# A change to a kernel

A Trainium2 kernel in raw Bass. Each change is traced through the code before it is run; then its result is given, and at the end why.

## The inputs

From the reference program:

~~~python
kernel_name = 'mk_adaln_d2_jaxref_r4_3f2461'
~~~

The reference program's inputs, by name, type and shape:

~~~text
L0_attn_query: float32 [8, 512, 256]
L0_attn_W_Q: float32 [16, 256, 1]
L0_attn_W_K: float32 [16, 256, 1]
L0_attn_W_V: float32 [16, 256, 64]
L0_attn_W_O: float32 [256, 64, 16]
L0_ffn_router_w: float32 [256, 4]
L0_ffn_router_b: float32 [4]
L0_ffn_w1: float32 [4, 256, 1024]
L0_ffn_w3: float32 [4, 256, 1024]
L0_ffn_w2: float32 [4, 1024, 256]
L0_c: float32 [8, 256]
L0_wmod: float32 [256, 1536]
L1_attn_w_qkvw: float32 [256, 1024]
L1_attn_w_out: float32 [256, 256]
L1_ffn_Wr: float32 [256, 8]
L1_ffn_br: float32 [8]
L1_ffn_W1: float32 [8, 256, 1024]
L1_ffn_W2: float32 [8, 1024, 256]
L1_c: float32 [8, 256]
L1_wmod: float32 [256, 1536]
~~~

## The kernel

This version passes the check below. Parts that the changes do not touch are left out, as marked.

~~~python
import math
import concourse.bass as bass
from concourse import mybir
fp32 = mybir.dt.float32
i32 = mybir.dt.int32
f16 = mybir.dt.float16
ALU = mybir.AluOpType
ACT = mybir.ActivationFunctionType
AX = mybir.AxisListType
B, S, D = 8, 512, 256
T = B * S
NT = T // 128
PI = math.pi
BIGW = 39680
class Sem:
    def __init__(self, sem):
        self.sem, self.n = sem, 0
    def up(self, by):
        self.n += by
        return (self, self.n)
class Queue:
    def __init__(self, name):
        self.name, self.items, self.done, self.seen = name, [], None, {}
    def wait(self, *tokens):
        most = {}
        def collect(ts):
            for t in ts:
                if isinstance(t, list):
                    collect(t)
                elif t is not None:
                    most[t[0]] = max(most.get(t[0], 0), t[1])
        collect(tokens)
        for sem, n in most.items():
            if self.seen.get(sem, 0) < n:
                self.seen[sem] = n
                self.items.append(lambda e, s=sem.sem, n=n: e.wait_ge(s, n))
    def __call__(self, f, *after, mark=True):
        self.wait(*after)
        if not mark:
            self.items.append(f)
            return None
        t = self.done.up(1)
        self.items.append(lambda e, f=f, s=t[0].sem: f(e).then_inc(s, 1))
        return t
    def dma(self, sem, out, in_, *after):
        self.wait(*after)
        t = sem.up(16)
        self.items.append(lambda e: e.dma_start(out, in_).then_inc(sem.sem, 16))
        return t
    def scatter(self, sem, out, idx, in_, *after):
        self.wait(*after)
        t = sem.up(16)
        self.items.append(lambda e: e.indirect_dma_start(
            out, bass.IndirectOffsetOnAxis(idx, 0), in_, None).then_inc(sem.sem, 16))
        return t
    def gather(self, sem, out, in_, idx, *after):
        self.wait(*after)
        t = sem.up(16)
        self.items.append(lambda e: e.indirect_dma_start(
            out, None, in_, bass.IndirectOffsetOnAxis(idx, 0)).then_inc(sem.sem, 16))
        return t
    def play(self, e):
        for f in self.items:
            f(e)
class Ring:
    def __init__(self, bufs):
        self.bufs, self.free, self.i = bufs, [[] for _ in bufs], -1
    def next(self):
        self.i = (self.i + 1) % len(self.bufs)
        free, self.free[self.i] = self.free[self.i], []
        return self.bufs[self.i], free, self.free[self.i]
def program(nc, x_in, wqk_in, wv_in, wo_in, rw_in, rb_in, w1_in, w3_in, w2_in, c0_in, m0_in,
# ... lines 73 to 75 left out
    with ctx:
        def sb(name, shape, dt=fp32):
            return ctx.enter_context(nc.sbuf_tensor(name, shape, dt))
        def sem(name):
            return Sem(ctx.enter_context(nc.semaphore(name)))
        X = sb("X", [128, NT, D])
        BIG = sb("BIG", [128, BIGW])
# ... lines 83 to 85 left out
        tri = sb("tri", [128, 128], f16)
        atri = sb("atri", [128, 128], f16)
        stri = sb("stri", [128, 128], f16)
        ones = sb("ones", [128, 128], f16)
        sel = sb("sel", [8, 8, 128])
        MOD = sb("MOD", [8, 2, 6 * D])
        modT = sb("modT", [128, 2, 4, 8])
# ... lines 93 to 99 left out
        ps = [ctx.enter_context(nc.psum_tensor(f"ps{i}", [128, 512], fp32)) for i in range(8)]
        def dram(name, shape, dt=fp32):
            return nc.dram_tensor(name, shape, dt, kind="Internal").ap()
        def shaped(v, shape):
            if len(shape) == 1:
                return v
            names = "abcdef"[:len(shape)]
            return v.rearrange(f"p ({' '.join(names)}) -> p {' '.join(names)}",
                               **{k: s for k, s in zip(names[1:], shape[1:])})
        def view(off, *shape, dt=None, parts=128):
            n = math.prod(shape)
            words = n // 2 if dt == f16 else n
            assert off + words <= BIGW, (off, shape)
            v = BIG[0:parts, off:off + words]
            return shaped(v.bitcast(dt) if dt is not None else v, shape)
        class Area:
            def __init__(self, start):
                self.at = start
            def __call__(self, *shape, dt=None, parts=128):
                v = view(self.at, *shape, dt=dt, parts=parts)
                n = math.prod(shape)
                self.at += (n + 1) // 2 if dt == f16 else n
                return v
            def ring(self, n, *shape, dt=None):
                return Ring([self(*shape, dt=dt) for _ in range(n)])
            def pair(self, *shape):
                return self(*shape, dt=f16), self(*shape, dt=f16)
            def pairs(self, n, *shape):
                return Ring([self.pair(*shape) for _ in range(n)])
        pe, dve, act, pool, sp = (Queue(n) for n in ("pe", "dve", "act", "pool", "sp"))
        def phase_sems(n):
            for q in (pe, dve, act, pool):
                q.done = sem(f"{q.name}_{n}")
        def now(*queues):
            return [(q.done, q.done.n) for q in (queues or (pe, dve, act, pool)) if q.done.n]
        def mm(out, lhsT, rhs, start, stop, *after, mark=False):
            return pe(lambda e: e.matmul(out, lhsT, rhs, start=start, stop=stop, skip_group_check=True),
                      *after, mark=mark)
        def mm3(out, lhs, rhs, start, stop, *after, mark=False):
            mm(out, lhs[0], rhs[0], start, False, *after)
            mm(out, lhs[0], rhs[1], False, False)
            return mm(out, lhs[1], rhs[0], False, stop, mark=mark)
        def tp(out, in_, *after, mark=False, n=128):
            return pe(lambda e: e.transpose(out, in_, ident[0:n, 0:n]), *after, mark=mark)
        def tp16(out, in_, *after, mark=False):
            return pe(lambda e: e.transpose(out, in_, ident16[:, :]), *after, mark=mark)
        def copy(q, out, in_, *after):
            if q is act:
                return act(lambda e: e.activation(out, in_, ACT.Copy), *after)
            return q(lambda e: e.tensor_copy(out, in_), *after)
        def tt(q, out, a, b, op, *after):
            return q(lambda e: e.tensor_tensor(out, a, b, op), *after)
        def split(pair, src, q_lo, *after):
            h = copy(act, pair[0], src, *after)
            return [h, tt(q_lo, pair[1], src, pair[0], ALU.subtract, h)]
        def bank(i, *shape, dt=None):
            n = math.prod(shape)
            if dt == f16:
                return shaped(ps[i][:, 0:n // 2].bitcast(f16), shape)
            return shaped(ps[i][:, 0:n], shape)
        def bc(ap, axis, n):
            a = ap.unsqueeze(axis)
            shape = list(a.shape)
            shape[axis] = n
            return a.broadcast_to(shape)
        def pipeline(n, stages, begin=0, end=None):
            steps = n + len(stages) - 1
            for t in range(begin, steps if end is None else min(end, steps)):
                for s in reversed(range(len(stages))):
                    if 0 <= t - s < n:
                        stages[s](t - s)
        phase_sems(0)
        l_x = [sem(f"l_x{i}") for i in range(4)]
        xt = []
        xv = x_in.rearrange("(t p) d -> p t d", p=128)
        l_c = sem("l_c")
        area = Area(22912)
        WM = area(2, 2, 6 * D)
        CS = area(2, D, parts=8)
        cT = area(2, 2, 8)
        GT = area(2, 2, D, parts=8)
        mod_end = area.at
        sp.dma(l_c, CS[:, 0, :], c0_in)
        sp.dma(l_c, CS[:, 1, :], c1_in)
        for i in range(4):
            xt.append(sp.dma(l_x[i], X[:, 8 * i:8 * i + 8, :], xv[:, 8 * i:8 * i + 8, :]))
            if i == 0:
                sp.dma(l_c, WM[:, 0], m0_in.rearrange("(k p) n -> p k n", p=128))
                t_c = sp.dma(l_c, WM[:, 1], m1_in.rearrange("(k p) n -> p k n", p=128))
        t = [pool(lambda e, a=a, v=v: e.memset(a, v)) for a, v in
             ((ident[:, :], 0.0), (tri[:, :], 1.0), (stri[:, :], 1.0), (atri[:, :], 1.0),
              (ones[:, :], 1.0), (sel[:, :, :], 0.0), (half_pi[:, :], PI / 2))]
        def affine(ap, cmp, fill, base, pattern, cm, *after):
            return pool(lambda e: e.affine_select(out=ap, in_=ap, compare_op=cmp, fill=fill, base=base,
                                                  pattern=pattern, channel_multiplier=cm), *after)
        def iota(ap, pattern, base=0, cm=0, *after):
            return pool(lambda e: e.iota(ap, pattern, base=base, channel_multiplier=cm,
                                         allow_small_or_imprecise_dtypes=True), *after)
        t_id = affine(ident[:, :], ALU.not_equal, 1.0, 0, [[-1, 128]], 1, t[0])
        t_tri = affine(tri[:, :], ALU.is_ge, 0.0, 0, [[1, 128]], -1, t[1])
        t_stri = affine(stri[:, :], ALU.is_ge, 0.0, -1, [[1, 128]], -1, t[2])
        t_atri = affine(atri[:, :], ALU.is_ge, 0.0, -1, [[-1, 128]], 1, t[3])
        t_sel = affine(sel[:, :, :], ALU.not_equal, 1.0, 0, [[-1, 8], [0, 128]], 1, t[5])
        t_id16 = copy(pool, ident16[:, :], ident[:, :], t_id)
        iota(pcol[:, :], [[0, 1]], 0, 1)
        iota(iota_p[:, :], [[1, 128]])
        t_iota = iota(tile_no[:, :, :], [[NT, 2], [1, NT]], 1)
        t_ones, t_hp = t[4], t[6]
        t_silu = act(lambda e: e.activation(CS, CS, ACT.Silu), t_c)
        pT = bank(0, 2, 2, 8)
        for l in range(2):
            for k in range(2):
                t_tp = tp(pT[:, l, k, :], CS[:, l, k * 128:(k + 1) * 128], t_silu, t_id, mark=True, n=8)
        t_cT = copy(dve, cT, pT, t_tp)
        t_prev = None
        modt = []
        for l in range(2):
            for j in range(3):
                for k in range(2):
                    t_m = mm(ps[1 + j][0:8, :], cT[:, l, k, :], WM[:, l, k, 512 * j:512 * j + 512],
                             k == 0, k == 1, t_cT, t_prev, mark=(k == 1))
            for j in range(3):
                t_prev = copy(dve, MOD[:, l, 512 * j:512 * j + 512], ps[1 + j][0:8, :], t_m)
            pc = bank(4 + l, 4, 8)
            for blk in range(4):
                for k in range(2):
                    t_m = mm(pc[:, blk, :], WM[:, l, k, 128 * blk:128 * blk + 128], cT[:, l, k, :],
                             k == 0, k == 1, mark=(k == 1))
            t_mt = copy(dve, modT[:, l, :, :], pc, t_m)
            t_mt = dve(lambda e, l=l: e.tensor_scalar(modT[:, l, 2:4, :], modT[:, l, 2:4, :], 1.0, None, ALU.add), t_mt)
            modt.append(t_mt)
        gview = MOD.rearrange("b l (u v d) -> b l u v d", u=2, v=3)[:, :, :, 2, :]
        cview = MOD.rearrange("b l (u v d) -> b l u v d", u=2, v=3)[:, :, :, 1, :]
        for l in range(2):
            g = gview[:, l]
            t1 = dve(lambda e, g=g, l=l: e.tensor_scalar(GT[:, l], g, -1.0, None, ALU.mult), t_prev)
            t1 = tt(dve, GT[:, l], GT[:, l], g, ALU.max, t1)
            t1 = dve(lambda e, g=g, l=l: e.tensor_scalar(GT[:, l], GT[:, l], 0.25, None, ALU.max), t1)
            t2 = dve(lambda e, g=g: e.tensor_scalar(g, g, 0.0, 2.0, ALU.is_ge, ALU.mult), t1)
            t2 = dve(lambda e, g=g, l=l: e.scalar_tensor_tensor(out=g, in0=g, scalar=-1.0, in1=GT[:, l],
                                                                op0=ALU.add, op1=ALU.mult), t2)
            t_mod = dve(lambda e, l=l: e.tensor_scalar(cview[:, l], cview[:, l], 1.0, None, ALU.add), t2)
        t_mod_done = now(pe, dve, act)
        bn_last = [None] * 4
        def tile_stats(i, *ready):
            r = i % 4
            a = dve(lambda e: e.bn_stats(bnst[:, r, :], X[:, i, :]), bn_last[r], *ready)
            bn_last[r] = dve(lambda e: e.bn_aggr(stat[:, i, :], bnst[:, r, :]), a)
            return bn_last[r]
        def rstd_of(i, j, *ready):
            a = dve(lambda e: e.tensor_scalar(rstd[:, i:j], stat[:, i:j, 1], 1e-5, None, ALU.add), *ready)
            a = act(lambda e: e.activation(rstd[:, i:j], rstd[:, i:j], ACT.Sqrt), a)
            return dve(lambda e: e.reciprocal(rstd[:, i:j], rstd[:, i:j]), a)
        def xnorm(dst, i, *after):
            return dve(lambda e: e.tensor_scalar(dst, X[:, i, :], stat[:, i, 0:1], rstd[:, i:i + 1],
                                                 ALU.subtract, ALU.mult), *after)
        def settled(i, y, t_rstd):
            a = tile_stats(i, y)
            if i % 8 == 7:
                t_rstd.append(rstd_of(i - 7, i + 1, a))
        def norm_T(l, place, rings, banks, t_stats, tiles, ends):
            xn_ring, v_ring = rings
            got = {}
            def first(n):
                xn, free, users = xn_ring.next()
                got[n] = xn, xnorm(xn, tiles[n], t_stats(tiles[n]), free), users
            def second(n):
                xn, a, users = got[n]
                bk, bfree, busers = banks.next()
                for k in range(2):
                    m = tp(bk[:, k * 128:(k + 1) * 128], xn[:, k * 128:(k + 1) * 128], a, bfree, mark=(k == 1))
                users.append(m)
                got[n] = bk, m, busers
            def third(n):
                bk, m, busers = got[n]
                b = tiles[n] // 4
                v, vfree, vusers = v_ring.next()
                for k in range(2):
                    a = act(lambda e, k=k: e.activation(
                        v[:, k, :], bk[:, k * 128:(k + 1) * 128], ACT.Identity,
                        bias=modT[:, l, k, b:b + 1], scale=modT[:, l, 2 + k, b:b + 1]), m, modt[l], vfree)
                busers.append(a)
                got[n] = v, a, vusers
            def fourth(n):
                v, a, vusers = got.pop(n)
                hi, lo, src = place(n, v)
                a = copy(act, hi, src, a)
                a = tt(pool, lo, src, hi, ALU.subtract, a)
                vusers.append(a)
                ends.append(a)
            return [first, second, third, fourth]
        def gates(l, which, bk, b, *after):
            return mm(bk[:, 0:256], sel[0:8, b, :], MOD[0:8, l, (2 + 3 * which) * D:(3 + 3 * which) * D],
                      True, True, t_mod, t_sel, *after, mark=True)
        def slab_list(l):
            E, ins = ((4, ((w1_in, 2), (w3_in, 2), (w2_in, 8))), (8, ((v1_in, 2), (v2_in, 8))))[l]
            return [(x, n, w[x].rearrange("(k p) n -> p k n", p=128), k) for x in range(E) for n, (w, k) in enumerate(ins)]
        WD = [dram("WD0", [128, 4 * 3 * 4096], f16), dram("WD1", [128, 8 * 2 * 4096], f16)]
        st_sem = [sem(f"l_st{i}") for i in range(2)]
        sv_sem = [sem(f"l_sv{i}") for i in range(2)]
        conv_n = [0]
        def converter(l, stage, halves, q_lo):
            nslab = (3, 2)[l]
            todo = [(*slab, hf) for slab in slab_list(l) for hf in range(2)]
            got = {}
            def load(c):
                x, n, src, k, hf = todo[c]
                st, free, users = stage.next()
                got[c] = st, sp.dma(st_sem[c % 2], shaped(st, (k // 2, 2048 // k)),
                                    src[:, hf * k // 2:(hf + 1) * k // 2, :], free), users
            def step(c):
                if c == 0:
                    load(0)
                if c + 1 < len(todo):
                    load(c + 1)
                x, n, src, k, hf = todo[c]
                st, a, users = got.pop(c)
                pr, pfree, pusers = halves.next()
                s_ = split(pr, st, q_lo, a, pfree)
                users.extend(s_)
                for m in range(2):
                    at = (x * 2 * nslab + m * nslab + n) * 2048 + hf * 1024
                    pusers.append(sp.dma(sv_sem[c % 2], WD[l][:, at:at + 1024], pr[m], s_))
            return [lambda c=c: step(c) for c in range(len(todo))]
        area = Area(0)
        hTh, hTl = area.pair(2, T)
        QC = area(NT, 32)
        QS = area(NT, 32)
        TH = area(NT, 32)
        DN = TH[:, 0:16, :].rearrange("p a b -> p (a b)").rearrange("p (t n) -> p t n", n=16)
        D2 = TH[:, 16:32, :].rearrange("p a b -> p (a b)").rearrange("p (t n) -> p t n", n=16)
        Wqk, Wv, Wo = area.pair(2, 32), area.pair(2, 1024), area.pair(8, D)
        stage = area.ring(2, 1024)
        halves = area.pairs(2, 1024)
        xnr, vr0 = area.ring(3, D), area.ring(2, 2, 128)
        GB = area(8, D)
        lap = area.at
        assert lap <= 22912, lap
        wst = view(mod_end, 4160)
        l_w = sem("l_w")
        t_lw = sp.dma(l_w, shaped(wst[:, 0:64], (2, 32)), wqk_in.rearrange("(k p) n -> p k n", p=128))
        t_lw = sp.dma(l_w, shaped(wst[:, 64:2112], (2, 1024)), wv_in.rearrange("(k p) n -> p k n", p=128))
        t_lw = sp.dma(l_w, shaped(wst[:, 2112:4160], (8, 256)), wo_in.rearrange("(k p) n -> p k n", p=128))
        ts = []
        for q4 in range(4):
            for i in range(8 * q4, 8 * q4 + 8):
                a = tile_stats(i, xt[i // 8])
            ts.append(rstd_of(8 * q4, 8 * q4 + 8, a))
        t_w = split([w.rearrange("p a b -> p (a b)") for w in Wqk], wst[:, 0:64], dve, t_lw)
        t_w += split([w.rearrange("p a b -> p (a b)") for w in Wv], wst[:, 64:2112], dve, t_lw)
        t_w += split([w.rearrange("p a b -> p (a b)") for w in Wo], wst[:, 2112:4160], dve, t_lw)
        tr = Ring([ps[6], ps[7]])
        t_hT = []
        stages = norm_T(0, lambda n, v: (hTh[:, :, n * 128:(n + 1) * 128], hTl[:, :, n * 128:(n + 1) * 128], v),
                        (xnr, vr0), tr, lambda i: ts[i // 8], range(NT), t_hT)
        qkp = [bank(i, 16, 32) for i in range(2)]
        t_qks = []
        def hT_of(i, k):
            return hTh[:, k, i * 128:(i + 1) * 128], hTl[:, k, i * 128:(i + 1) * 128]
        def qk_of(i):
            for k in range(2):
                m = mm3(qkp[i // 16][:, i % 16, :], hT_of(i, k), (Wqk[0][:, k, :], Wqk[1][:, k, :]),
                        k == 0, k == 1, t_hT[i], t_w, t_cT, mark=(k == 1))
            t_qks.append(m)
        pipeline(NT, stages + [lambda i: None, qk_of])
        t_qk = t_qks[-1]
        t_th = [act(lambda e, j=j: e.activation(TH[:, 16 * j:16 * j + 16, :], qkp[j], ACT.Tanh), t_qk) for j in range(2)]
        t_qc = act(lambda e: e.activation(QC, TH, ACT.Sin, bias=half_pi[:, 0:1], scale=PI / 4), t_th, t_hp)
        t_qs = act(lambda e: e.activation(QS, TH, ACT.Sin, scale=PI / 4), t_th)
        area = Area(lap)
        KVF = area.ring(2, 2, 1024)
        KVP = area.pairs(3, 2, 1024)
        cks = view(area.at, 2, 2, NT, 16, dt=f16)
        TM = area.ring(2, 2, 1024)
        HT = area.pairs(2, 8, 128)
        YG = Ring(xnr.bufs[0:2])
        area_b = area.at
        for j, src, tq in ((0, QC, t_qc), (1, QS, t_qs)):
            tk = split((cks[:, 0, j], cks[:, 1, j]), src[:, :, 16:32], dve, tq, t_mod_done, t_w)
            o = bank(2 + j, 8, 4, 16)
            for m in range(2):
                s4 = cks[:, m, j].rearrange("p (b c) n -> p b c n", c=4)
                mm(o, tri[:, :], s4, m == 0, False, tk, t_tri, t_ones)
                for back in range(1, 4):
                    for b in range(8):
                        end = m == 1 and back == 3 and b == 7
                        t_cum = mm(o[:, b, back:4, :], ones[:, :], s4[:, b, 0:4 - back, :], False, end, mark=end)
        cumc = bank(2, NT, 16)
        cums = bank(3, NT, 16)
        a = tt(dve, DN, QC[:, :, 0:16], cumc, ALU.mult, t_cum)
        b_ = tt(dve, D2, QS[:, :, 0:16], cums, ALU.mult, t_cum)
        a = dve(lambda e: e.scalar_tensor_tensor(out=DN, in0=DN, scalar=1e-6, in1=D2, op0=ALU.add, op1=ALU.add), a, b_)
        a = dve(lambda e: e.reciprocal(DN, DN), a)
        b_ = tt(dve, QC[:, :, 0:16], QC[:, :, 0:16], DN, ALU.mult, a)
        t_q = tt(dve, QS[:, :, 0:16], QS[:, :, 0:16], DN, ALU.mult, a)
        t_gb = None
        for b in range(8):
            g = gates(0, 0, ps[4], b, t_mod_done, t_gb)
            t_gb = copy(dve, GB[:, b, :], ps[4][:, 0:256], g)
        vr = Ring([ps[4], ps[5]])
        vr.free = [[t_gb], []]
        tr2 = tr
        acc_free = [t_q, b_]
        t_kv0 = now(pe, dve, act)
        def heads_of(ap, n=8):
            return ap.rearrange("p (h e) -> p h e", e=64)
        def l0_values(i):
            kvf, free, users = KVF.next()
            kvp, pfree, pusers = KVP.next()
            ends = []
            for hf in range(2):
                bk, bfree, busers = vr.next()
                for k in range(2):
                    a = mm3(bk[:, :], hT_of(i, k), [w[:, k, hf * 512:hf * 512 + 512] for w in Wv],
                            k == 0, k == 1, bfree, mark=(k == 1))
                for j, q in ((0, QC), (1, QS)):
                    cut = slice(hf * 512, hf * 512 + 512)
                    f = tt(dve, heads_of(kvf[:, j, cut]), heads_of(bk[:, :]),
                           bc(q[:, i, 16 + 8 * hf:24 + 8 * hf], 2, 64), ALU.mult, a, free, t_kv0)
                    busers.append(f)
                    s_ = split((kvp[0][:, j, cut], kvp[1][:, j, cut]), kvf[:, j, cut], pool, f, pfree)
                    users.extend(s_)
                    ends.extend(s_)
            return kvp, ends, pusers
        def l0_out(i, hd, t_hd, hd_users):
            ht, hfree, husers = HT.next()
            cp = []
            for q in range(2):
                bk, bfree, busers = tr2.next()
                for j in range(4):
                    a = tp(bk[:, j * 128:(j + 1) * 128], hd[:, (4 * q + j) * 128:(4 * q + j + 1) * 128], t_hd, bfree,
                           mark=(j == 3))
                hd_users.append(a)
                s_ = split([h[:, 4 * q:4 * q + 4, :] for h in ht], bk[:, :].rearrange("p (j n) -> p j n", j=4), dve, a, hfree)
                busers.extend(s_)
                cp.append(s_)
            return ht, cp, husers
        def l0_proj(i, ht, cp, husers):
            bk, bfree, busers = vr.next()
            for j in range(8):
                m = mm3(bk[:, 0:256], [h[:, j, :] for h in ht], [w[:, j, :] for w in Wo],
                        j == 0, j == 7, cp[j // 4], bfree, mark=(j == 7))
            husers.append(m)
            yg, yfree, yusers = YG.next()
            y = tt(dve, yg, bk[:, 0:256], GB[:, i // 4, :], ALU.mult, m, yfree)
            busers.append(y)
            y = tt(dve, X[:, i, :], X[:, i, :], yg, ALU.add, y)
            yusers.append(y)
            return y
        t_x = []
        late = None
        steps = converter(0, stage, halves, pool)
        vals = [l0_values(0), l0_values(1)]
        for i in range(NT):
            kv, ends, kusers = vals[i]
            first = i % 4 == 0
            for j in range(2):
                for hf in range(2):
                    for m2 in range(2):
                        end = j == 1 and hf == 1 and m2 == 1
                        m = mm(ps[2 * j + hf][:, :], tri[:, :], kv[m2][:, j, hf * 512:hf * 512 + 512],
                               first and m2 == 0, False, ends, acc_free, mark=end)
            tm, tfree, tusers = TM.next()
            reads = []
            for j, q in ((0, QC), (1, QS)):
                for hf in range(2):
                    reads.append(tt(dve, heads_of(tm[:, j, hf * 512:hf * 512 + 512]), heads_of(ps[2 * j + hf][:, :]),
                                    bc(q[:, i, 8 * hf:8 * hf + 8], 2, 64), ALU.mult, m, tfree))
            if late is not None:
                got = l0_out(*late)
            if i + 2 < NT:
                vals.append(l0_values(i + 2))
            acc_free = reads
            if i % 4 != 3:
                for j in range(2):
                    for hf in range(2):
                        for m2 in range(2):
                            end = j == 1 and hf == 1 and m2 == 1
                            m = mm(ps[2 * j + hf][:, :], atri[:, :], kv[m2][:, j, hf * 512:hf * 512 + 512], False, True,
                                   reads, t_atri, mark=end)
            kusers.append(m)
            t_hd = tt(dve, tm[:, 0], tm[:, 0], tm[:, 1], ALU.add, reads)
            if late is not None:
                settled(late[0], l0_proj(late[0], *got), t_x)
            late = (i, tm[:, 0], t_hd, tusers)
            if 2 <= i < 2 + len(steps):
                steps[i - 2]()
        got = l0_out(*late)
        settled(late[0], l0_proj(late[0], *got), t_x)
        t_conv = [[(s_, s_.n) for s_ in sv_sem]]
        def moe(l, E, CH, w_rt, b_rt, gated, ready, t_x, t_wd):
            NS = CH * NT + E - 1
            nslab = 3 if gated else 2
            span = 2 * nslab * 2048
            HB = dram(f"HB{l}", [T, 2 * D], f16)
            YT = dram(f"YT{l}", [(CH * NT + NS) * 128, D])
            area = Area(E * span // 2)
            SL = [area(NT) for c in range(CH)]
            GV = [area(NT) for c in range(CH)]
# ... lines 499 to 504 left out
            RW = area.pair(2, E)
            RB = area(E)
            sp.dma(l_r, RWf, w_rt.rearrange("(k p) n -> p k n", p=128), ready)
            t_r = sp.dma(l_r, RB, b_rt.unsqueeze(0).broadcast_to([128, E]), ready)
            t_rw = split([w.rearrange("p a b -> p (a b)") for w in RW], RWf.rearrange("p a b -> p (a b)"), dve, t_r, ready)
            LG = area(NT, E)
            HR = area.ring(4, D)
            HP = area.ring(3, 2, D, dt=f16)
            HTR = area.ring(2, 4, 128, dt=f16)
            HBv = HB.rearrange("(t p) d -> p t d", p=128)
            everything = now()
            trb = Ring([ps[6], ps[7]])
            trb.free = [list(everything) for _ in range(2)]
            scb = Ring([ps[4], ps[5]])
            scb.free = [list(everything) for _ in range(2)]
            lgp = bank(0, NT, E)
            l_hb = [sem(f"l_hb{l}_{i}") for i in range(3)]
            l_ew = sem(f"l_ew{l}")
            for x in range(E):
                t_w = sp.dma(l_ew, BIG16[:, x * span:(x + 1) * span], WD[l][:, x * span:(x + 1) * span], ready, t_wd)
            def rows_T(src, *after):
                bk, bfree, busers = trb.next()
                b16 = shaped(bk[:, 0:256].bitcast(f16), (4, 128))
                for k in range(4):
                    m = tp16(b16[:, k, :], src[:, k * 128:(k + 1) * 128], *after, bfree, mark=(k == 3))
                return b16, m, busers
            got, t_lg = {}, []
            def h_rows(i):
                b = i // 4
                if i % 4 == 0:
                    sc, sfree, susers = scb.next()
                    got["sc"] = sc, susers, mm(sc[:, :], sel[0:8, b, :], MOD[0:8, l, 3 * D:5 * D], True, True,
                                               t_mod, t_sel, sfree, mark=True)
                sc, susers, t_sc = got["sc"]
                h, hfree, husers = HR.next()
                a = xnorm(h, i, t_x[i // 8], hfree, ready)
                a = tt(dve, h, h, sc[:, 256:512], ALU.mult, a, t_sc)
                a = tt(dve, h, h, sc[:, 0:256], ALU.add, a)
                if i % 4 == 3:
                    susers.append(a)
                got[i] = h, a, husers
            def h_split(i):
                h, a, husers = got[i]
                hp, pfree, pusers = HP.next()
                s_ = split((hp[:, 0, :], hp[:, 1, :]), h, pool, a, pfree)
                husers.extend(s_)
                flat = hp.rearrange("p a b -> p (a b)")
                pusers.append(sp.dma(l_hb[i % 3], HBv[:, i, :], flat, s_))
                got[i] = flat, s_, pusers
            def h_turn(i):
                flat, s_, pusers = got[i]
                b16, m, busers = rows_T(flat, s_)
                pusers.append(m)
                got[i] = b16, m, busers
            def h_copy(i):
                b16, m, busers = got[i]
                ht, tfree, tusers = HTR.next()
                a = copy(act, ht, b16, m, tfree)
                busers.append(a)
                got[i] = ht, a, tusers
            def logits(i):
                ht, a, tusers = got.pop(i)
                for k in range(2):
                    m = mm3(lgp[:, i, :], (ht[:, k, :], ht[:, 2 + k, :]), [w[:, k, :] for w in RW], k == 0, k == 1,
                            a, t_rw, everything, mark=(k == 1))
                tusers.append(m)
                t_lg.append(m)
            pipeline(NT, [h_rows, h_split, h_turn, h_copy, logits])
            m = t_lg[-1]
            t_hb = [(s_, s_.n) for s_ in l_hb]
            cur = tt(dve, LG, lgp, bc(RB, 1, NT), ALU.add, m, t_r)
            late_words = area.at
            MX, W3, PR = area(NT), area(NT, E), area(NT, E)
            AL = area(NT, E, dt=f16)
            OH = [area(NT, E) for _ in range(CH)]
            dec = area(E)
            t_io = iota(dec, [[-1, E]], E, 0, ready)
            if CH == 2:
                cur = dve(lambda e: e.tensor_reduce(MX, LG, AX.X, ALU.max), cur)
                cur = tt(dve, PR, LG, bc(MX, 2, E), ALU.subtract, cur)
                cur = act(lambda e: e.activation(PR, PR, ACT.Exp), cur)
# ... lines 586 to 627 left out
            PS_ = area(NT, E)
# ... lines 629 to 638 left out
            if l:
                dve.wait(now(pe, act, pool), t_hb)
            cmp_ = lap(NS, E)
            cur = tt(dve, cmp_, bc(ends_, 1, NS), bc(it128, 2, E), ALU.is_le, cur, t_it)
# ... lines 643 to 647 left out
            G = 8
# ... lines 649 to 686 left out
            HIN = area.ring(3, 2 * D, dt=f16)
            HTT = area.ring(2, 4, 128, dt=f16)
            UP = area.ring(2, 1024)
            UPT = area.pairs(1 if l else 2, 8, 128)
            YO = area.ring(2, D)
# ... lines 692 to 702 left out
            def reg(j):
                def f(e):
                    regs.pop(j - 3, None)
                    regs[j] = e.value_load(ei[0:1, j:j + 1], min_val=0, max_val=(E - 1) * span)
                pe.wait(t_ei, t_w)
                pe.items.append(f)
            def mm_w(out, lhs, j, at, n, start, stop, *after, mark=False):
                for p, (m, w) in enumerate(((0, 0), (0, 1), (1, 0))):
                    r = pe(lambda e, m=m, w=w, p=p: e.matmul(
                        out, lhs[m], BIG16[:, bass.ds(regs[j] + (w * nslab * 2048 + at), n)],
                        start=start and p == 0, stop=stop and p == 2, skip_group_check=True),
                        *after, mark=mark and p == 2)
                return r
            def fetch(j):
                h, hfree, husers = HIN.next()
                return h, pool.gather(l_hi[j % 3], h, HB, gi[:, j:j + 1], t_gi, t_hb, hfree), husers
            def turn(j, h, a, husers):
                b16, m, busers = rows_T2(h, a)
                husers.append(m)
                ht, tfree, tusers = HTT.next()
                a = copy(act, ht, b16, m, tfree)
                busers.append(a)
                return ht, a, tusers
            def rows_T2(src, *after):
                bk, bfree, busers = trb.next()
                b16 = shaped(bk[:, 0:256].bitcast(f16), (4, 128))
                for k in range(4):
                    m = tp16(b16[:, k, :], src[:, k * 128:(k + 1) * 128], *after, bfree, mark=(k == 3))
                return b16, m, busers
# ... lines 732 to 762 left out
            def down(j, ut, cp, tusers):
                bk, bfree, busers = yb.next()
                for n in range(8):
                    m = mm_w(bk[:, 0:256], [h[:, n, :] for h in ut], j, (nslab - 1) * 2048 + 256 * n, 256, n == 0, n == 7,
                             cp[n // 4], bfree, mark=(n == 7))
                tusers.append(m)
                y, yfree, yusers = YO.next()
                a = copy(act, y, bk[:, 0:256], m, yfree)
                busers.append(a)
                yusers.append(pool.scatter(l_yo[j % 2], YT, yi[:, j:j + 1], y, a, t_yi))
# ... lines 773 to 801 left out
            YI = area.ring(3, CH, 4, D)
# ... lines 803 to 808 left out
            def rows_in(g):
                gk, gfree, gusers = gb.next()
                t_g = gates(l, 1, gk, g, gfree, everything)
                y4, yfree, yusers = YI.next()
                for c in range(CH):
                    t_y4 = sp.dma(l_yi[g % 3], y4[:, c], YTv[:, c, 4 * g:4 * g + 4, :], t_ys, yfree, everything)
                got[g] = gk, t_g, gusers, y4, t_y4, yusers
# ... lines 816 to 832 left out
            def stats_in(i):
                if l == 0:
                    settled(i, got.pop(i + 100), outs)
# ... lines 836 to 847 left out
        def finished(i, a):
            if i % 4 == 3:
                sp.dma(l_o, ov[:, i - 3:i + 1, :], X[:, i - 3:i + 1, :], a)
# ... lines 851 to 855 left out
        if phases >= 3:
# ... lines 857 to 860 left out
            QK = area.ring(2, 16, 256)
            PB = area.ring(3, 2, 16, 64)
            PV = area.ring(1, 2, 1024)
            ET = area.ring(2, 16, 16, 16)
            DF = area.ring(2, 2, 16, 16)
            SM = area.ring(4, 2, 16)
            RS = area.ring(1, 16, 16)
            OB = area.ring(2, 16, 64)
# ... lines 869 to 880 left out
            OW = dram("OW", [T * 4, 64])
# ... lines 882 to 886 left out
            def place(n, v):
                h0, b = 4 * (n // 4), n % 4
                def at(h_):
                    return h_.rearrange("p k (h b t) -> p k h b t", h=16, b=4)[:, :, h0:h0 + 4, b, :]
                return at(HFh), at(HFl), v.rearrange("p k (h t) -> p k h t", h=4)
            t_read = [None] * 16
            def norms(bh):
                ends = []
                tiles = [16 * bh + 4 * (n % 4) + n // 4 for n in range(16)]
                return ends, norm_T(1, place, (xnr, vr1), tr, lambda i: t_x[i // 8], tiles, ends)
# ... lines 897 to 942 left out
            def totals(et, a):
                bk, bfree, busers = eb.next()
                for k in range(16):
                    m = mm(bk[:, 0:256], ident[:, :], et[:, k].rearrange("p q f -> p (q f)"), k == 0, k == 15,
                           a, bfree, mark=(k == 15))
                return bk, m, busers
# ... lines 949 to 961 left out
            def rs4(ob):
                return ob.rearrange("p q (f d) -> p q f d", d=4)
# ... lines 964 to 969 left out
            N = 64
            def do_scores(s_):
                if s_ < N:
                    qk, free, t_cp, qusers = bufs[s_ // 8]
                    sc[s_] = scores(qk, t_cp, s_ % 8)
            def do_soft(s_):
                if s_ < N:
                    if s_ % 8 == 0:
                        chunk[s_ // 8] = ET.next()
                    et, efree, eusers = chunk[s_ // 8]
                    sf[s_] = soft(et, efree, s_ % 8, *sc.pop(s_))
# ... lines 981 to 984 left out
            for s_ in range(N):
# ... lines 986 to 990 left out
                if c < 7:
                    if c == 3 and q2 < 4:
                        if q2 == 0:
                            ends, stages = norms(1)
                            stages[3] = (lambda f: lambda n: (act.wait(t_read[4 * (n // 4):4 * (n // 4) + 4]), f(n)))(stages[3])
                        pipeline(16, stages, 4 * q2, 4 * q2 + 4 if q2 < 3 else None)
                    if q2 == 2:
# ... lines 998 to 1016 left out
            OI, OIP, OIT, YG = area.ring(4, D), area.ring(2, 2, D, dt=f16), area.ring(2, 4, 128, dt=f16), area.ring(2, D)
# ... lines 1018 to 1022 left out
            GS = area.ring(2, D)
            t_x2 = []
            got = {}
            def w_load(i):
                oi, free, users = OI.next()
                got[i] = oi, sp.dma(l_oi[i % 4], oi, OWv[i], t_ow, free), users
            def w_split(i):
                oi, a, users = got[i]
                op_, pfree, pusers = OIP.next()
                s_ = split((op_[:, 0, :], op_[:, 1, :]), oi, pool, a, pfree)
                users.extend(s_)
                got[i] = op_.rearrange("p a b -> p (a b)"), s_, pusers
            def w_turn(i):
                fl, s_, pusers = got[i]
                bk, bfree, busers = tr.next()
                b16 = shaped(bk[:, 0:256].bitcast(f16), (4, 128))
                for k in range(4):
                    m = tp16(b16[:, k, :], fl[:, k * 128:(k + 1) * 128], s_, bfree, mark=(k == 3))
                pusers.append(m)
                got[i] = b16, m, busers
            def w_copy(i):
                b16, m, busers = got[i]
                ot, tfree, tusers = OIT.next()
                a = copy(act, ot, b16, m, tfree)
                busers.append(a)
                got[i] = ot, a, tusers
# ... lines 1049 to 1062 left out
            def w_add(i):
                bk, m, busers, (gs, susers, t_g) = got.pop(i)
                yg, yfree, yusers = YG.next()
                y = tt(dve, yg, bk[:, 0:256], gs, ALU.mult, m, yfree, t_g)
                busers.append(y)
                if i % 4 == 3:
                    susers.append(y)
                y = tt(dve, X[:, i, :], X[:, i, :], yg, ALU.add, y)
                yusers.append(y)
                settled(i, y, t_x2)
# ... lines 1073 to 1078 left out
        if phases < 4:
            for i in range(3, NT, 4):
                finished(i, now())
        sp.wait((l_o, l_o.n))
        block = ctx.enter_context(nc.Block())
        block.sync(sp.play)
# ... lines 1085 to 1102 left out
def kernel(**inputs):
    import numpy as np
    import concourse.bacc as bacc
    from concourse.bass_utils import run_bass_kernel_spmd
    nc = bacc.Bacc("TRN2", target_bir_lowering=False, num_devices=1)
    arrays = {f"in_{k}": v for k, v in lay_out(inputs, np).items()}
    args = [nc.dram_tensor(k, v.shape, mybir.dt.from_np(v.dtype), kind="ExternalInput").ap() for k, v in arrays.items()]
    out = nc.dram_tensor("out_0", (T, D), fp32, kind="ExternalOutput").ap()
    program(nc, *args, out)
    r = run_bass_kernel_spmd(nc, [arrays], core_ids=[0])
    return r.results[0]["out_0"].reshape(B, S, D)
~~~

## The check

Each version is built for the chip and then run in the instruction-level simulator with its race detector on. The run must end, and the outputs must be finite and agree with the reference within bounds. A version can fail by a data race, a semaphore race, a deadlock, NaN or inf, wrong values, a read of memory that it has not written, or a refusal by the build. The simulator fills memory that was never written with NaN and refuses most reads of bytes that still belong to an earlier tile.

## Change 1, to the kernel above

~~~diff
--- before.py
+++ after.py
@@ -179,13 +179,22 @@
         cT = area(2, 2, 8)
         GT = area(2, 2, D, parts=8)
         mod_end = area.at
+        wst = area(4160)
+        l_m = [sem(f"l_m{l}") for l in range(2)]
+        l_w = sem("l_w")
+        def load_x(i):
+            xt.append(sp.dma(l_x[i], X[:, 8 * i:8 * i + 8, :], xv[:, 8 * i:8 * i + 8, :]))
         sp.dma(l_c, CS[:, 0, :], c0_in)
-        sp.dma(l_c, CS[:, 1, :], c1_in)
-        for i in range(4):
-            xt.append(sp.dma(l_x[i], X[:, 8 * i:8 * i + 8, :], xv[:, 8 * i:8 * i + 8, :]))
-            if i == 0:
-                sp.dma(l_c, WM[:, 0], m0_in.rearrange("(k p) n -> p k n", p=128))
-                t_c = sp.dma(l_c, WM[:, 1], m1_in.rearrange("(k p) n -> p k n", p=128))
+        t_c = sp.dma(l_c, CS[:, 1, :], c1_in)
+        load_x(0)
+        t_wm = [sp.dma(l_m[0], WM[:, 0], m0_in.rearrange("(k p) n -> p k n", p=128))]
+        load_x(1)
+        sp.dma(l_w, shaped(wst[:, 0:64], (2, 32)), wqk_in.rearrange("(k p) n -> p k n", p=128))
+        sp.dma(l_w, shaped(wst[:, 64:2112], (2, 1024)), wv_in.rearrange("(k p) n -> p k n", p=128))
+        t_lw = sp.dma(l_w, shaped(wst[:, 2112:4160], (8, 256)), wo_in.rearrange("(k p) n -> p k n", p=128))
+        load_x(2)
+        load_x(3)
+        t_wm.append(sp.dma(l_m[1], WM[:, 1], m1_in.rearrange("(k p) n -> p k n", p=128)))
         t = [pool(lambda e, a=a, v=v: e.memset(a, v)) for a, v in
              ((ident[:, :], 0.0), (tri[:, :], 1.0), (stri[:, :], 1.0), (atri[:, :], 1.0),
               (ones[:, :], 1.0), (sel[:, :, :], 0.0), (half_pi[:, :], PI / 2))]
@@ -211,35 +220,31 @@
             for k in range(2):
                 t_tp = tp(pT[:, l, k, :], CS[:, l, k * 128:(k + 1) * 128], t_silu, t_id, mark=True, n=8)
         t_cT = copy(dve, cT, pT, t_tp)
-        t_prev = None
-        modt = []
-        for l in range(2):
-            for j in range(3):
-                for k in range(2):
-                    t_m = mm(ps[1 + j][0:8, :], cT[:, l, k, :], WM[:, l, k, 512 * j:512 * j + 512],
-                             k == 0, k == 1, t_cT, t_prev, mark=(k == 1))
-            for j in range(3):
-                t_prev = copy(dve, MOD[:, l, 512 * j:512 * j + 512], ps[1 + j][0:8, :], t_m)
-            pc = bank(4 + l, 4, 8)
+        modt, t_mods, t_row = [], [], [None] * 3
+        def mod_columns(l):
+            pc = bank(4, 4, 8)
             for blk in range(4):
                 for k in range(2):
                     t_m = mm(pc[:, blk, :], WM[:, l, k, 128 * blk:128 * blk + 128], cT[:, l, k, :],
-                             k == 0, k == 1, mark=(k == 1))
-            t_mt = copy(dve, modT[:, l, :, :], pc, t_m)
-            t_mt = dve(lambda e, l=l: e.tensor_scalar(modT[:, l, 2:4, :], modT[:, l, 2:4, :], 1.0, None, ALU.add), t_mt)
-            modt.append(t_mt)
+                             k == 0, k == 1, t_cT, t_wm[l], modt, mark=(k == 1))
+            a = copy(dve, modT[:, l, :, :], pc, t_m)
+            modt.append(dve(lambda e: e.tensor_scalar(modT[:, l, 2:4, :], modT[:, l, 2:4, :], 1.0, None, ALU.add), a))
+        def mod_rows(l, j):
+            for k in range(2):
+                t_m = mm(ps[1 + j][0:8, :], cT[:, l, k, :], WM[:, l, k, 512 * j:512 * j + 512],
+                         k == 0, k == 1, t_cT, t_wm[l], t_row[j], mark=(k == 1))
+            t_row[j] = copy(dve, MOD[:, l, 512 * j:512 * j + 512], ps[1 + j][0:8, :], t_m)
         gview = MOD.rearrange("b l (u v d) -> b l u v d", u=2, v=3)[:, :, :, 2, :]
         cview = MOD.rearrange("b l (u v d) -> b l u v d", u=2, v=3)[:, :, :, 1, :]
-        for l in range(2):
+        def mod_gates(l):
             g = gview[:, l]
-            t1 = dve(lambda e, g=g, l=l: e.tensor_scalar(GT[:, l], g, -1.0, None, ALU.mult), t_prev)
+            t1 = dve(lambda e: e.tensor_scalar(GT[:, l], g, -1.0, None, ALU.mult), t_row)
             t1 = tt(dve, GT[:, l], GT[:, l], g, ALU.max, t1)
-            t1 = dve(lambda e, g=g, l=l: e.tensor_scalar(GT[:, l], GT[:, l], 0.25, None, ALU.max), t1)
-            t2 = dve(lambda e, g=g: e.tensor_scalar(g, g, 0.0, 2.0, ALU.is_ge, ALU.mult), t1)
-            t2 = dve(lambda e, g=g, l=l: e.scalar_tensor_tensor(out=g, in0=g, scalar=-1.0, in1=GT[:, l],
-                                                                op0=ALU.add, op1=ALU.mult), t2)
-            t_mod = dve(lambda e, l=l: e.tensor_scalar(cview[:, l], cview[:, l], 1.0, None, ALU.add), t2)
-        t_mod_done = now(pe, dve, act)
+            t1 = dve(lambda e: e.tensor_scalar(GT[:, l], GT[:, l], 0.25, None, ALU.max), t1)
+            t2 = dve(lambda e: e.tensor_scalar(g, g, 0.0, 2.0, ALU.is_ge, ALU.mult), t1)
+            t2 = dve(lambda e: e.scalar_tensor_tensor(out=g, in0=g, scalar=-1.0, in1=GT[:, l],
+                                                      op0=ALU.add, op1=ALU.mult), t2)
+            t_mods.append(dve(lambda e: e.tensor_scalar(cview[:, l], cview[:, l], 1.0, None, ALU.add), t2))
         bn_last = [None] * 4
         def tile_stats(i, *ready):
             r = i % 4
@@ -274,11 +279,16 @@
                 bk, m, busers = got[n]
                 b = tiles[n] // 4
                 v, vfree, vusers = v_ring.next()
+                a = []
                 for k in range(2):
-                    a = act(lambda e, k=k: e.activation(
-                        v[:, k, :], bk[:, k * 128:(k + 1) * 128], ACT.Identity,
-                        bias=modT[:, l, k, b:b + 1], scale=modT[:, l, 2 + k, b:b + 1]), m, modt[l], vfree)
-                busers.append(a)
+                    src, add, by = bk[:, k * 128:(k + 1) * 128], modT[:, l, k, b:b + 1], modT[:, l, 2 + k, b:b + 1]
+                    if n % 2:
+                        a.append(dve(lambda e, k=k, src=src, add=add, by=by: e.tensor_scalar(
+                            v[:, k, :], src, by, add, ALU.mult, ALU.add), m, modt[l], vfree))
+                    else:
+                        a.append(act(lambda e, k=k, src=src, add=add, by=by: e.activation(
+                            v[:, k, :], src, ACT.Identity, bias=add, scale=by), m, modt[l], vfree))
+                busers.extend(a)
                 got[n] = v, a, vusers
             def fourth(n):
                 v, a, vusers = got.pop(n)
@@ -290,7 +300,7 @@
             return [first, second, third, fourth]
         def gates(l, which, bk, b, *after):
             return mm(bk[:, 0:256], sel[0:8, b, :], MOD[0:8, l, (2 + 3 * which) * D:(3 + 3 * which) * D],
-                      True, True, t_mod, t_sel, *after, mark=True)
+                      True, True, t_mods[l], t_sel, *after, mark=True)
         def slab_list(l):
             E, ins = ((4, ((w1_in, 2), (w3_in, 2), (w2_in, 8))), (8, ((v1_in, 2), (v2_in, 8))))[l]
             return [(x, n, w[x].rearrange("(k p) n -> p k n", p=128), k) for x in range(E) for n, (w, k) in enumerate(ins)]
@@ -335,24 +345,22 @@
         GB = area(8, D)
         lap = area.at
         assert lap <= 22912, lap
-        wst = view(mod_end, 4160)
-        l_w = sem("l_w")
-        t_lw = sp.dma(l_w, shaped(wst[:, 0:64], (2, 32)), wqk_in.rearrange("(k p) n -> p k n", p=128))
-        t_lw = sp.dma(l_w, shaped(wst[:, 64:2112], (2, 1024)), wv_in.rearrange("(k p) n -> p k n", p=128))
-        t_lw = sp.dma(l_w, shaped(wst[:, 2112:4160], (8, 256)), wo_in.rearrange("(k p) n -> p k n", p=128))
         ts = []
-        for q4 in range(4):
+        def x_stats(q4):
             for i in range(8 * q4, 8 * q4 + 8):
                 a = tile_stats(i, xt[i // 8])
             ts.append(rstd_of(8 * q4, 8 * q4 + 8, a))
-        t_w = split([w.rearrange("p a b -> p (a b)") for w in Wqk], wst[:, 0:64], dve, t_lw)
-        t_w += split([w.rearrange("p a b -> p (a b)") for w in Wv], wst[:, 64:2112], dve, t_lw)
-        t_w += split([w.rearrange("p a b -> p (a b)") for w in Wo], wst[:, 2112:4160], dve, t_lw)
+        x_stats(0)
+        mod_columns(0)
+        x_stats(1)
+        t_w = []
+        def weight(pair, a, b):
+            t_w.extend(split([w.rearrange("p a b -> p (a b)") for w in pair], wst[:, a:b], dve, t_lw))
         tr = Ring([ps[6], ps[7]])
         t_hT = []
         stages = norm_T(0, lambda n, v: (hTh[:, :, n * 128:(n + 1) * 128], hTl[:, :, n * 128:(n + 1) * 128], v),
                         (xnr, vr0), tr, lambda i: ts[i // 8], range(NT), t_hT)
-        qkp = [bank(i, 16, 32) for i in range(2)]
+        qkp = [bank(i, 16, 32) for i in (0, 5)]
         t_qks = []
         def hT_of(i, k):
             return hTh[:, k, i * 128:(i + 1) * 128], hTl[:, k, i * 128:(i + 1) * 128]
@@ -361,8 +369,26 @@
                 m = mm3(qkp[i // 16][:, i % 16, :], hT_of(i, k), (Wqk[0][:, k, :], Wqk[1][:, k, :]),
                         k == 0, k == 1, t_hT[i], t_w, t_cT, mark=(k == 1))
             t_qks.append(m)
-        pipeline(NT, stages + [lambda i: None, qk_of])
+        grb = Ring([ps[1], ps[2], ps[3]])
+        def gate_rows(b):
+            bk, bfree, busers = grb.next()
+            a = copy(dve, GB[:, b, :], bk[:, 0:256], gates(0, 0, bk, b, t_row, bfree))
+            busers.append(a)
+            t_gbs.append(a)
+        t_gbs = []
+        mods = {4: lambda: weight(Wqk, 0, 64), 7: lambda: weight(Wv, 64, 2112), 9: lambda: weight(Wo, 2112, 4160), 2: lambda: x_stats(2), 5: lambda: x_stats(3), 3: lambda: mod_rows(0, 0), 6: lambda: mod_rows(0, 1),
+                8: lambda: mod_rows(0, 2), 11: lambda: mod_columns(1), 12: lambda: mod_rows(1, 0),
+                14: lambda: mod_rows(1, 1), 16: lambda: mod_rows(1, 2), 18: lambda: mod_gates(0),
+                20: lambda: mod_gates(1)}
+        for b in range(8):
+            mods[22 + b] = lambda b=b: gate_rows(b)
+        stages += [lambda i: None, qk_of]
+        for t in range(NT + len(stages) - 1):
+            if t in mods:
+                mods[t]()
+            pipeline(NT, stages, t, t + 1)
         t_qk = t_qks[-1]
+        t_mod_done = now(pe, dve, act)
         t_th = [act(lambda e, j=j: e.activation(TH[:, 16 * j:16 * j + 16, :], qkp[j], ACT.Tanh), t_qk) for j in range(2)]
         t_qc = act(lambda e: e.activation(QC, TH, ACT.Sin, bias=half_pi[:, 0:1], scale=PI / 4), t_th, t_hp)
         t_qs = act(lambda e: e.activation(QS, TH, ACT.Sin, scale=PI / 4), t_th)
@@ -374,33 +400,13 @@
         HT = area.pairs(2, 8, 128)
         YG = Ring(xnr.bufs[0:2])
         area_b = area.at
-        for j, src, tq in ((0, QC, t_qc), (1, QS, t_qs)):
-            tk = split((cks[:, 0, j], cks[:, 1, j]), src[:, :, 16:32], dve, tq, t_mod_done, t_w)
-            o = bank(2 + j, 8, 4, 16)
-            for m in range(2):
-                s4 = cks[:, m, j].rearrange("p (b c) n -> p b c n", c=4)
-                mm(o, tri[:, :], s4, m == 0, False, tk, t_tri, t_ones)
-                for back in range(1, 4):
-                    for b in range(8):
-                        end = m == 1 and back == 3 and b == 7
-                        t_cum = mm(o[:, b, back:4, :], ones[:, :], s4[:, b, 0:4 - back, :], False, end, mark=end)
-        cumc = bank(2, NT, 16)
-        cums = bank(3, NT, 16)
-        a = tt(dve, DN, QC[:, :, 0:16], cumc, ALU.mult, t_cum)
-        b_ = tt(dve, D2, QS[:, :, 0:16], cums, ALU.mult, t_cum)
-        a = dve(lambda e: e.scalar_tensor_tensor(out=DN, in0=DN, scalar=1e-6, in1=D2, op0=ALU.add, op1=ALU.add), a, b_)
-        a = dve(lambda e: e.reciprocal(DN, DN), a)
-        b_ = tt(dve, QC[:, :, 0:16], QC[:, :, 0:16], DN, ALU.mult, a)
-        t_q = tt(dve, QS[:, :, 0:16], QS[:, :, 0:16], DN, ALU.mult, a)
-        t_gb = None
-        for b in range(8):
-            g = gates(0, 0, ps[4], b, t_mod_done, t_gb)
-            t_gb = copy(dve, GB[:, b, :], ps[4][:, 0:256], g)
+        cumb = [bank(2 + j, 8, 4, 16) for j in range(2)]
+        tks = [split((cks[:, 0, j], cks[:, 1, j]), src[:, :, 16:32], dve, tq, t_mod_done, t_w)
+               for j, src, tq in ((0, QC, t_qc), (1, QS, t_qs))]
         vr = Ring([ps[4], ps[5]])
-        vr.free = [[t_gb], []]
+        vr.free = [list(modt), list(t_th)]
         tr2 = tr
-        acc_free = [t_q, b_]
-        t_kv0 = now(pe, dve, act)
+        t_kv0 = now(pe, dve, act, pool)
         def heads_of(ap, n=8):
             return ap.rearrange("p (h e) -> p h e", e=64)
         def l0_values(i):
@@ -421,6 +427,25 @@
                     users.extend(s_)
                     ends.extend(s_)
             return kvp, ends, pusers
+        vals = [l0_values(0)]
+        for j in range(2):
+            for m in range(2):
+                s4 = cks[:, m, j].rearrange("p (b c) n -> p b c n", c=4)
+                mm(cumb[j], tri[:, :], s4, m == 0, False, tks[j], t_tri, t_ones)
+                for back in range(1, 4):
+                    for b in range(8):
+                        end = m == 1 and back == 3 and b == 7
+                        t_cum = mm(cumb[j][:, b, back:4, :], ones[:, :], s4[:, b, 0:4 - back, :], False, end, mark=end)
+        cumc = bank(2, NT, 16)
+        cums = bank(3, NT, 16)
+        a = tt(dve, DN, QC[:, :, 0:16], cumc, ALU.mult, t_cum)
+        b_ = tt(dve, D2, QS[:, :, 0:16], cums, ALU.mult, t_cum)
+        a = dve(lambda e: e.scalar_tensor_tensor(out=DN, in0=DN, scalar=1e-6, in1=D2, op0=ALU.add, op1=ALU.add), a, b_)
+        a = dve(lambda e: e.reciprocal(DN, DN), a)
+        b_ = tt(dve, QC[:, :, 0:16], QC[:, :, 0:16], DN, ALU.mult, a)
+        t_q = tt(dve, QS[:, :, 0:16], QS[:, :, 0:16], DN, ALU.mult, a)
+        acc_free = [t_q, b_]
+        vals.append(l0_values(1))
         def l0_out(i, hd, t_hd, hd_users):
             ht, hfree, husers = HT.next()
             cp = []
@@ -449,7 +474,6 @@
         t_x = []
         late = None
         steps = converter(0, stage, halves, pool)
-        vals = [l0_values(0), l0_values(1)]
         for i in range(NT):
             kv, ends, kusers = vals[i]
             first = i % 4 == 0
@@ -534,7 +558,7 @@
                 if i % 4 == 0:
                     sc, sfree, susers = scb.next()
                     got["sc"] = sc, susers, mm(sc[:, :], sel[0:8, b, :], MOD[0:8, l, 3 * D:5 * D], True, True,
-                                               t_mod, t_sel, sfree, mark=True)
+                                               t_mods[l], t_sel, sfree, mark=True)
                 sc, susers, t_sc = got["sc"]
                 h, hfree, husers = HR.next()
                 a = xnorm(h, i, t_x[i // 8], hfree, ready)
~~~

### Trace

1. The hunks, in order.
- H1: `wst` now comes from `area(4160)`; new semaphores `l_m0`, `l_m1`; `l_w` moves up; DMAs reordered; `t_c` covers only the two `CS` loads.
- H2: modulation becomes `mod_columns` (always `ps[4]`), `mod_rows` (`ps[1+j]`, `t_row`) and `mod_gates` (`t_mods`); the early `t_mod_done` goes.
- H3: `third` uses VectorE for odd `n`, ScalarE for even `n`.
- H4, H10: `gates` and `h_rows` use `t_mods[l]`.
- H5: `x_stats` and `weight` become functions; `qkp[1]` moves from `ps[1]` to `ps[5]`.
- H6: `gate_rows` on a ring `ps[1..3]`; the `mods` table is interleaved with pipeline steps; `t_mod_done` is taken afterwards.
- H7: the `cks` splits are hoisted; `vr.free = [list(modt), list(t_th)]`; `t_kv0` includes `pool`.
- H8, H9: `l0_values(0)` precedes the cumulative matmuls, `l0_values(1)` follows `t_q`.

2. Loads. `area.at == mod_end`, so `wst` keeps its address: 22912 + 6144 + 512 + 32 + 1024 = 30624, ending at 34784 ≤ 39680. `t_c` is `l_c` ≥ 32, `t_wm[l]` is `l_m[l]` ≥ 16, `t_lw` is `l_w` ≥ 48: each is the full count of its semaphore. Both `WM` readers list `t_wm[l]`, which replaces the old cover through `t_c`.

3. Trace-time availability. Six stages, 37 steps; stage s handles item t−s, and `mods[t]` runs first. `first(8)` needs `ts[1]` (made before the loop), `first(16)` `ts[2]` (t=2), `first(24)` `ts[3]` (t=5). `third(0)` at t=2 needs `modt[0]`, appended by `mod_columns(0)`. `gate_rows(0)` at t=22 needs `t_mods[0]` (t=18). Waits are built when issued, on tokens already issued, so no cycle can form. `qk_of(0)` at t=5 finds the `Wqk` split (t=4) in `t_w`; later calls also pick up `Wv` (t=7) and `Wo` (t=9), and `qk_of(31)` therefore puts all of `t_w` behind TensorE before `l0_values`.

4. `ps[4]` reuse. `mod_columns(1)` at t=11 passes `modt`, then `[modt[0]]`, the `tensor_scalar` that waited on `copy(dve, modT[:, l, :, :], pc, t_m)` of layer 0. The overwrite follows the read. The four `blk` groups run one after another, so each `start` clears bits only of finished groups. The copy waits for the last `t_m`.

5. `ps[1..3]`. `mod_rows(1, j)` waits on `t_row[j]`, the layer-0 copy out of the same bank. `mod_gates(0)` at t=18 waits on `t_row`, by then the three layer-1 copies (t=12, 14, 16); the maximum count of `dve.done` covers the layer-0 copies as well. `gate_rows`: b=0,1,2 take `ps[1]`, `ps[2]`, `ps[3]` with empty `bfree`, covered by `t_row`; b=3 takes `ps[1]` with `bfree` = copy of b=0; b=7 takes `ps[1 + 7 % 3]` = `ps[2]` after the copy of b=4. `gates` reads `MOD[0:8, 0, 512:768]`, last written by `t2`, which `t_mods[0]` follows.

6. `qkp`. `ps[0]` holds `pT` until `t_cT`, and `qk_of` lists `t_cT`. `ps[5]` has no earlier user now that `pc` stays in bank 4. Its readers are the `t_th` activations behind `t_qk`. The move matters because `qk_of(16)` at t=21 would otherwise meet `gate_rows`; banks 0 and 5 are outside `grb`.

7. `third` on VectorE. `tensor_scalar(v, src, by, add, ALU.mult, ALU.add)` gives src·by + add, the same as Identity with `scale=by`, `bias=add`. One tensor input lies in PSUM; both pointer scalars are fp32 in SBUF. Parity check: `tr` alternates `ps[6]`, `ps[7]` with n, so one bank is read by one engine only, and `busers.extend(a)` holds both reads for `second(n+2)`. `vfree` is the `pool` subtraction of `fourth(n-2)`, which waited on the ScalarE copy of `v`. At step t, `fourth(t-3)` is issued before `third(t-2)`; `fourth(t-4)`, owner of that slot, was issued at t−1. `copy(act, hi, src, a)` takes a list, which `collect` flattens. In layer 1 the ring `tr` and `vr1` are defined in lines left out; the waits printed do not depend on parity.

8. `cks` splits. Do they overwrite live bytes? `cks` aliases `TM`, past `lap` + 4096 + 6144 words. `lap` = 8192 + 3072 + 64 + 2048 + 2048 + 2048 + 2048 + 768 + 512 + 2048 = 22848, so `cks` spans 33088..34112, inside `wst` (30624..34784). The splits wait on `t_w` and `t_mod_done`, so the readers of `wst` are finished.

9. Cumulative matmuls into `ps[2]`, `ps[3]`. Last readers: the `GB` copies of b=7 (`ps[2]`) and b=5 (`ps[3]`). The first matmul waits on `tks[j]`, whose ScalarE copy waited on `t_mod_done`, now taken after t=36 and containing every VectorE token. Closed transitively.

10. `l0_values(0)` early. `ps[4]` waits on `modt`, `ps[5]` on `t_th`: both last readers. `kvf` (22848..26944) overlays `WM`; the write waits on `t_kv0`, which holds the TensorE count through `t_qk`, past all `WM` matmuls. `kvp` (26944..33088) overlays `WM`, `CS`, `cT`, `GT`, `wst`; its writers follow `f`, hence `t_kv0`, which holds the VectorE and ScalarE counts. It ends at 33088, exactly where `cks` begins. It reads `q[:, i, 16 + 8*hf : 24 + 8*hf]` after `t_qc`, `t_qs` (in `t_kv0`); the later scaling writes columns 0:16 only. `hTl`, written on `pool`, was awaited by `qk_of` through `t_hT[i]`.

11. Removed waits. The old `t_kv0` included `t_q`; the new one does not. `DN`/`D2` overwrite `TH`: the writers wait on `t_cum`, behind `tks[1]`, behind `t_qs`, whose count exceeds `t_qc`. The main loop's first matmuls overwrite `ps[0..3]` after `acc_free = [t_q, b_]`, which follows the reads of `cumc`, `cums` and, through `t_cum`, `t_th` on `ps[0]`; the `ps[1]` copy of b=6 has a lower VectorE count than `t_q`. `reads` use `QC`/`QS[:, i, 0:16]` and write `tm` over `cks`: they wait on `m`, which followed `t_q` and `t_cum`. `GB` in `l0_proj` is read on VectorE, which waited on its own count in `t_kv0`, covering `t_gbs`.

12. Accumulation interleaving. `l0_values(0)` uses banks 4 and 5, the cumulative groups banks 2 and 3; no `start` lands in a bank with an open group. The Trainium skill, PSUM — Partial Sum Buffer, states that matmuls complete in program order, so the single `t_cum` covers both banks.

13. `t_mod` users. The two printed ones became `t_mods[l]`; `t_mods[0]` follows all six `MOD` copies and the `cview[:, 0]` update, which covers `MOD[0:8, 0, 3*D:5*D]`. Bodies such as `project` and `w_product` are left out. Net new semaphores: two.

14. Weighing. No step found an unordered access, a partial semaphore count or a cycle. The riskiest new access is the cumulative matmul overwriting `ps[2]`/`ps[3]` after the `gate_rows` copies, closed by `t_mod_done` in the `tks` splits; next come the `kvf`/`kvp` writes over `WM` and `wst`, closed by `t_kv0`. The version should pass, with the remaining risk in a detector objection to a transitive order.

Verdict before the run: it passes the check (chance of passing: 80 in 100).

### Result

The version passed the check.

## Why change 1 passed

A near version failed with a data race:

~~~text
PsumBankConflict: PSUM bank conflict (core 0): DVE READ(ps6) and the earlier Activation READ(ps6) both use PSUM bank 6, partitions 0-31, and nothing orders them: the earlier instruction is Activation instruction #5 and engine DVE is only synchronized with Activation instructions through #4.
Prior Instruction I-2645 : ACT Activation wait:S[pe_0]>=9 out=[dt.float32@BIG_set+20288:[[39680, 128], [1, 128]]] in=[dt.float32@ps6_set:[[512, 128], [1, 128]], dt.float32@modT_set:[[64, 128], [1, 1]], dt.float32@modT_set+16:[[64, 128], [1, 1]], 0] func=ActivationFunctionType.Identity  update:S[act_0]++1
[cut]
~~~

From that version to this one:

~~~diff
--- before.py
+++ after.py
@@ -280,10 +280,13 @@
                 b = tiles[n] // 4
                 v, vfree, vusers = v_ring.next()
-                a = [act(lambda e: e.activation(
-                        v[:, 0, :], bk[:, 0:128], ACT.Identity,
-                        bias=modT[:, l, 0, b:b + 1], scale=modT[:, l, 2, b:b + 1]), m, modt[l], vfree),
-                     dve(lambda e: e.tensor_scalar(
-                         v[:, 1, :], bk[:, 128:256], modT[:, l, 3, b:b + 1], modT[:, l, 1, b:b + 1],
-                         ALU.mult, ALU.add), m, modt[l], vfree)]
+                a = []
+                for k in range(2):
+                    src, add, by = bk[:, k * 128:(k + 1) * 128], modT[:, l, k, b:b + 1], modT[:, l, 2 + k, b:b + 1]
+                    if n % 2:
+                        a.append(dve(lambda e, k=k, src=src, add=add, by=by: e.tensor_scalar(
+                            v[:, k, :], src, by, add, ALU.mult, ALU.add), m, modt[l], vfree))
+                    else:
+                        a.append(act(lambda e, k=k, src=src, add=add, by=by: e.activation(
+                            v[:, k, :], src, ACT.Identity, bias=add, scale=by), m, modt[l], vfree))
                 busers.extend(a)
                 got[n] = v, a, vusers
~~~

The change holds because in `third` one engine alone reads a given `bk`. The line `if n % 2:` chooses the engine per tile, so both halves `bk[:, 0:128]` and `bk[:, 128:256]` go to VectorE for odd `n` and to ScalarE for even `n`. `busers.extend(a)` puts both reads into the `bfree` that the next transpose into that bank awaits. With `tr = Ring([ps[6], ps[7]])` and one `banks.next()` per tile, layer 0 gives `ps[6]` to ScalarE and `ps[7]` to VectorE.

The near version split by half: `act` read `bk[:, 0:128]` and `dve` read `bk[:, 128:256]`. Both waited on `m, modt[l], vfree`, and neither waited on the other. The message names I-2645, an Identity activation reading 128 columns of `ps6`, and a DVE read of bank 6, partitions 0-31. It does not print the DVE instruction, but the counts identify it. Activation #5 follows the Silu and three `Sqrt` calls, and `pe_0` reaches 9 at the transposes of `second(0)`, so I-2645 belongs to `third(0)`. The DVE read of `ps[6]` issued next is the `tensor_scalar` of that tile, and VectorE had last waited on Activation #4, the `Sqrt` of `x_stats(2)`.

The rule is in the Trainium skill, PSUM — Partial Sum Buffer, and the message agrees with it: two engines on one bank and quadrant collide, even read against read at disjoint columns. In the original kernel both reads were on `act`. The simulator pass settles nothing about the chip (not run).

The trace in hindsight. Step 7 decided it: it checked that each transpose bank is read by one engine and that `busers.extend(a)` holds both reads, the place where the near version failed. The addresses recount correctly: `wst` 30624..34784, `lap` 22848, `cks` 33088..34112. Step 14 ranked the cumulative matmuls on `ps[2]`/`ps[3]` as riskiest and did not list `third`. Steps 7 and 13 rested on left-out lines for layer 1 (`tr`, `vr1`, `project`, `w_product`). The pass settles, for the simulator, the doubt over transitive orders through `t_mod_done`, `t_kv0` and `t_cum`, and over left-out users of `t_mod`.

To carry over. When PSUM evacuation is shared between ScalarE and VectorE, check that the split goes by bank or quadrant, or that one read waits on the other. Disjoint columns of one bank and quadrant still collide, read against read.
